# A change to a kernel

A Trainium2 kernel in raw Bass. Each change is traced through the code before it is run; then its result is given, and at the end why.

## The inputs

From the reference program:

~~~python
kernel_name = 'mk_adaln_ffn_d1_seqx_r4_7f282e'
_drawn_inputs = setup_inputs
def setup_inputs(seed: int=0):
    np.random.seed(seed)
    _w = jnp.asarray
    def _rec_inputs():
        import jax
        import jax.numpy as jnp
        _rk = jax.random.key(seed)
        x = -7.109e-05 + 0.9999 * jax.random.normal(jax.random.fold_in(_rk, 1), (32, 64, 1024), jnp.float32)
        _lenS = 64 - jax.random.randint(jax.random.fold_in(_rk, 7), (32,), 0, max(1, 64 // 4) + 1, jnp.int32)
        _lenS2 = 64 - jax.random.randint(jax.random.fold_in(_rk, 8), (32,), 0, max(1, 64 // 4) + 1, jnp.int32)
        itok_B_0_15 = jax.random.randint(jax.random.fold_in(_rk, 11), (32,), 0, 16, jnp.int32)
        return (x, itok_B_0_15)
    x, itok_B_0_15 = _rec_inputs()
    def _L0_cond_setup():
        import jax, jax.numpy as jnp
        import numpy as np
        B, C, T = (64, 64, 1024)
        S, D = (16, 64)
        key = jax.random.key(seed)
        k1, k2, k3 = jax.random.split(key, 3)
        x = jax.random.normal(k1, (B, C, T), dtype=jnp.float32)
        condition = jax.random.randint(k2, (B,), 0, S, dtype=jnp.int64)
        bound = float(np.sqrt(6.0 / C))
        weights = jax.random.uniform(k3, (S, C, D), dtype=jnp.float32, minval=-bound, maxval=bound)
        return {'x': x, 'condition': condition, 'weights': weights}
    _L0_cond_all = _L0_cond_setup()
    _L0_cond_in = {k: v for k, v in _L0_cond_all.items() if k in ('weights',)}
    del _L0_cond_all
    def _L0_ffn_setup():
        import jax, jax.numpy as jnp
        import numpy as np
        B, S, D, F = (4, 512, 1024, 4096)
        key = jax.random.key(seed)
        k = jax.random.split(key, 5)
        scale_in = 1.0 / np.sqrt(D)
        scale_out = 1.0 / np.sqrt(F)
        return {'input': jax.random.normal(k[0], (B, S, D), dtype=jnp.float32), 'inter_w': jax.random.normal(k[1], (D, F), dtype=jnp.float32) * scale_in, 'inter_b': jax.random.normal(k[2], (F,), dtype=jnp.float32) * 0.02, 'output_w': jax.random.normal(k[3], (F, D), dtype=jnp.float32) * scale_out, 'output_b': jax.random.normal(k[4], (D,), dtype=jnp.float32) * 0.02}
    _L0_ffn_all = _L0_ffn_setup()
    _L0_ffn_in = {k: v for k, v in _L0_ffn_all.items() if k in ('inter_w', 'inter_b', 'output_w', 'output_b')}
    del _L0_ffn_all
    return {'x': x, 'itok_B_0_15': itok_B_0_15, 'L0_cond_weights': _L0_cond_in['weights'], 'L0_ffn_inter_w': _L0_ffn_in['inter_w'], 'L0_ffn_inter_b': _L0_ffn_in['inter_b'], 'L0_ffn_output_w': _L0_ffn_in['output_w'], 'L0_ffn_output_b': _L0_ffn_in['output_b']}
def setup_inputs(seed=0):
    import zlib
    import numpy as np
    out = dict(_drawn_inputs(seed))
    spreads = {}
    factors = {'L0_ffn_inter_b': 5.585, 'L0_ffn_output_b': 3.976}
    for name, (base, spread) in spreads.items():
        noise = np.random.default_rng([zlib.crc32(name.encode()), seed]).standard_normal(out[name].shape)
        drawn = base * np.exp(spread * noise) if base else spread * noise
        out[name] = jnp.asarray(drawn.astype(out[name].dtype))
    for name, factor in factors.items():
        out[name] = (out[name] * factor).astype(out[name].dtype)
    return out
~~~

## The kernel

This version passes the check below. Parts that the changes do not touch are left out, as marked.

~~~python
from contextlib import ExitStack
import concourse.bass as bass
from concourse import mybir
F32 = mybir.dt.float32
F32R = mybir.dt.float32r
I32 = mybir.dt.int32
ALU = mybir.AluOpType
ACT = mybir.ActivationFunctionType
P = 128
BANK = 512
KIB = 1024
BASE = 1152
PRODUCTS = 7
FRESH = (0, 1, 5)
ROLE = (0, 1, 0, 1, 0, 1, 0)
def build(nc, x, itok, cond_w, w1, b1, w2, b2, out):
    B, C, D = x.shape
    SETS = cond_w.shape[0]
    F = w1.shape[1]
    PER = P // C
    PASSES = 2
    TILES = B // PER // PASSES
    KB = D // P
    KH = KB // 2
    GROUP = 512
    NG = F // GROUP
    PAIRS = 2 * NG
    CHUNKS = 2 * PRODUCTS
    S1STEPS = NG * CHUNKS
    S2STEPS = PAIRS * PRODUCTS
    STEPS = S1STEPS + S2STEPS
    RING = 3
    LAG = 5
    WARM = 11
    HRING = 4
    TB = 4
# ... lines 37 to 42 left out
    h_mem = nc.dram_tensor("h_mem", [PASSES, PRODUCTS, NG, P, 2 * BANK], F32, kind="Internal").ap()
    y_raw_mem = nc.dram_tensor("y_raw_mem", [KH, P, 4, BANK], F32, kind="Internal").ap()
    y_mem = nc.dram_tensor("y_mem", [PRODUCTS, P, 2, KH, BANK], F32, kind="Internal").ap()
    with ExitStack() as ctx:
        def at(name, kib, shape, dt=F32):
            return nc.alloc_sbuf_tensor_at(name, [P, *shape], dt, offset=BASE + int(kib * KIB))
        def sem(name):
            return ctx.enter_context(nc.semaphore(name))
# ... lines 51 to 56 left out
        b11 = t1_y = y_whole[2]
        b22 = y_whole[3]
        b12 = t3_y = y_whole[4]
        b21 = y_whole[5]
        t2_y = t4_y = y_whole[6]
        w1_raw = [at("w1_raw0", 112, [KB, GROUP]), at("w1_raw1", 128, [KB, GROUP])]
        c11, c12, c22, c21 = (at(n, 144 + 4 * i, [2, BANK]) for i, n in enumerate(("c11", "c12", "c22", "c21")))
        acc = at("acc", 128, [TILES, D])
        x1 = [at(f"x1_{j}", k, [D]) for j, k in enumerate((128, 132, 136, 140, 156, 216, 200, 184))]
        lhs = [at(f"lhs{i}", 160 + 4 * i, [2, BANK], F32R) for i in range(RING)]
        rhs = [at(f"rhs{i}", 172 + 4 * i, [2, BANK], F32R) for i in range(RING)]
        s4_w, s1_w, s2_w = (at(n, 172 + 4 * i, [KH, 2 * P]) for i, n in enumerate(("s4_w", "s1_w", "s2_w")))
        x0 = at("x0", 172, [TILES, D])
        y1_stage = [at(f"y1_stage{i}", 188 + 4 * i, [KB, P]) for i in range(2)]
        h_raw = [at(f"h_raw{i}", 184 + 4 * i, [2, BANK]) for i in range(HRING)]
        hs1, hs2, hs3, hs4 = (at(f"hs{i + 1}", 200 + 4 * i, [2, BANK]) for i in range(4))
        y1_in = at("y1_in", 184, [4, BANK])
        y1_out = [at(f"y1_out{i}", 192 + 4 * i, [2, BANK], F32R) for i in range(2)]
        cond_all = at("cond_all", 204, [SETS, C])[0:C]
        wdiag = at("wdiag", 208, [PASSES * TILES, P])
        b2_all = at("b2_all", 216, [D])
        b1_rows = at("b1_rows", 220, [P])
        b1_col = at("b1_col", 220.5, [F // P])
        itok_sb = at("itok_sb", 221, [B], I32)
        ones = at("ones", 96, [2 * P])
        table_ahead = at("table_ahead", 221.25, [8])
        ps = ctx.enter_context(nc.psum_tensor("ps", [P, 8, BANK], F32))
        itok_in = sem("itok_in")
        cond_in = sem("cond_in")
        b1_in = sem("b1_in")
        b2_in = sem("b2_in")
        x0_in = [sem(f"x0_in{j}") for j in range(TILES)]
        x0_half = [sem(f"x0_half{j}") for j in range(2)]
        x1_in = [sem(f"x1_in{j}") for j in range(TILES)]
        x_in = [sem(f"x_in{j}") for j in range(TILES)]
        w1_in = [[sem(f"w1_in{i}{k}") for k in range(2)] for i in range(2)]
        w2_in = {q: [sem(f"w2_in{q}{i}") for i in range(2)] for q in ("11", "12", "22", "21")}
        h_in = [sem(f"h_in{i}") for i in range(HRING)]
        y1_staged = [sem(f"y1_staged{i}") for i in range(2)]
        a11_in = sem("a11_in")
        y1_back = sem("y1_back")
        y1_kept = [sem(f"y1_kept{i}") for i in range(2)]
        y_in = [sem(f"y_in{i}") for i in range(PRODUCTS)]
        c11_kept, c21_kept, c22_kept = sem("c11_kept"), sem("c21_kept"), sem("c22_kept")
        hs_kept = [sem(f"hs_kept{i + 1}") for i in range(4)]
        out_kept = [sem(f"out_kept{i}") for i in range(5)]
        out_done, out_ended = sem("out_done"), sem("out_ended")
        ones_made = sem("ones_made")
        wdiag_zero = sem("wdiag_zero")
        picked = [sem(f"picked_{e}") for e in ("pool", "act", "dve")]
        picked1 = sem("picked1")
        s_made = [sem(f"s_made{i + 1}") for i in range(4)]
        t_made = [sem(f"t_made{i + 1}") for i in range(4)]
        cond_done = sem("cond_done")
        cond1_done = sem("cond1_done")
        step_done = sem("step_done")
        tile_done = sem("tile_done")
        kept_act = sem("kept_act")
        y1_taken = sem("y1_taken")
        y_hi = sem("y_hi")
        lhs_hi = sem("lhs_hi")
        rhs_hi = sem("rhs_hi")
        s1_copied = sem("s1_copied")
        p5_copied = sem("p5_copied")
        s2_copied = sem("s2_copied")
        c11_gelu, c12_gelu, c21_gelu, c22_gelu = (sem(f"{n}_gelu") for n in ("c11", "c12", "c21", "c22"))
        y1_hi = sem("y1_hi")
        b1_ready = sem("b1_ready")
        kept_dve = sem("kept_dve")
        y_t = sem("y_t")
        y_split = sem("y_split")
        lhs_lo = sem("lhs_lo")
        rhs_lo = sem("rhs_lo")
        c11_added, c12_added, c22_added = (sem(f"{n}_added") for n in ("c11", "c12", "c22"))
        hs_made = [sem(f"hs_made{i + 1}") for i in range(4)]
        b2_added = sem("b2_added")
        acc_added = sem("acc_added")
        y1_t = sem("y1_t")
        y1_split = sem("y1_split")
        block = ctx.enter_context(nc.Block())
        def blk(b):
            return slice(b * P, (b + 1) * P)
        def step1(h, g, c):
            return h * STEPS + g * CHUNKS + c
        def step2(h, j, q=0):
            return h * STEPS + S1STEPS + j * PAIRS + q
        def rhs_n(h, j, q=0):
            return h * S2STEPS + j * PAIRS + q
        def pair_of(j, q):
            return (q + PAIRS // 2) % PAIRS if j == PRODUCTS - 1 else q
        def bank1(h, g, role, p):
            return 4 * ((g + h) % 2) + 2 * role + p
        def bank2(h, j, tb):
            return 4 * ((ROLE[j] + h) % 2) + tb
        def w1_part(h, g, c):
            i, p = divmod(c, 2)
            raw = w1_raw[g % 2]
            lo, hi = slice(p * P, (p + 1) * P), slice((2 + p) * P, (3 + p) * P)
            return (raw[:, 0:KH, lo], s1_w[:, :, lo], s2_w[:, :, lo], s4_w[:, :, lo],
                    raw[:, 0:KH, hi], raw[:, KH:KB, lo], raw[:, KH:KB, hi])[i]
        def split1(s, part):
            return lhs[s % RING][:, part, :].rearrange("p (k f) -> p k f", k=KH)
        def w2_part(j, q):
            return (W11, W11, W11, W22, W12, W21, W21)[j][:, pair_of(j, q), :]
        def h_part(j, q):
            n = j * NG + q // 2
            return n % HRING, h_raw[n % HRING][:, q % 2, :]
        def y1_item(g, c):
            slot = 6 * (g - 1) + c // 2 - 1
            kb, i = divmod(slot, PRODUCTS + 2)
            return kb * PRODUCTS + i - 2 if 0 < g < NG - 1 and c in range(2, CHUNKS, 2) and i >= 2 else None
        BEHIND = (1, 1, 3, 3, 5, 5, 7, 9)
        def which(engine, i):
            return engine.value_load(itok_sb[0:1, i:i + 1], min_val=0, max_val=SETS - 1)
        def pick(i, number):
            j, s = divmod(i, PER)
            rows = slice(s * C, (s + 1) * C)
            return wdiag[rows, j:j + 1, rows], cond_all[:, bass.ds(number, 1), :]
        QUARTER = ((0, 0), (1, 1), (0, 1), (0, 1), (1, 1), (0, 0), (1, 0))
        ENDS = (slice(0, BANK // 2), slice(BANK // 2, BANK))
        ADDED = (2 * PRODUCTS - 1) * 2
        @block.sync
        def _(sp):
            def load_w1(h, g):
                i = g % 2
                n = h * NG + g
                if n >= 2 and g >= 2:
                    sp.wait_ge(lhs_lo, step1(h, g - 2, CHUNKS))
                for k in range(2):
                    cols = slice(0, GROUP)
                    if n == 0 and k == 0:
                        sp.dma_start(w1_raw[0][:, 0:KH, 0:2 * P], w1_v[:, 0:KH, 0:2 * P]).then_inc(a11_in, 16)
                        cols = slice(2 * P, GROUP)
                    sp.dma_start(w1_raw[i][:, k * KH:(k + 1) * KH, cols],
                                 w1_v[:, k * KH:(k + 1) * KH, g * GROUP + cols.start:g * GROUP + cols.stop]).then_inc(w1_in[i][k], 16)
            def keep(h, product, g, tile, done):
                sp.dma_start(h_mem[h, product, g], tile[:].rearrange("p b t -> p (b t)")).then_inc(done, 16)
            def keep_rest(h, g):
                n = h * NG + g + 1
                sp.wait_ge(hs_made[0], n)
                keep(h, 1, g, hs1, hs_kept[0])
                sp.wait_ge(c11_gelu, 2 * n)
                keep(h, 0, g, c11, c11_kept)
                if g == NG - 1:
                    load_h(h, HRING)
                if (h, g) == (0, 0):
                    for i in range(2):
                        sp.wait_ge(y1_staged[i], 32 * TB)
                    sp.dma_start(y1_in[:], y_raw_mem[0]).then_inc(y1_back, 16)
                sp.wait_ge(hs_made[2], n)
                keep(h, 4, g, hs3, hs_kept[2])
                sp.wait_ge(c21_gelu, 2 * n)
                keep(h, 5, g, c21, c21_kept)
                if g == NG - 1:
                    load_h(h, HRING + 1)
                sp.wait_ge(hs_made[1], n)
                keep(h, 2, g, hs2, hs_kept[1])
                sp.wait_ge(hs_made[3], n)
                keep(h, 3, g, hs4, hs_kept[3])
            def load_h(h, n):
                j, i = divmod(n, NG)
                g = (i + NG // 2) % NG if j == PRODUCTS - 1 else i
                kept = (c11_kept, hs_kept[0], hs_kept[1], hs_kept[3], hs_kept[2], c21_kept, c22_kept)[j]
                sp.wait_ge(kept, 16 * (h * NG + g + 1))
                if n >= HRING:
                    sp.wait_ge(lhs_lo, step2(h, 0, 2 * (n - HRING) + 2))
                elif h > 0:
                    sp.wait_ge(lhs_lo, step2(h - 1, PRODUCTS))
                else:
                    sp.wait_ge(y1_kept[n % 2], 16 * KH * PRODUCTS // 2)
                sp.dma_start(h_raw[n % HRING][:].rearrange("p b t -> p (b t)"), h_mem[h, j, g]).then_inc(h_in[n % HRING], 16)
            def load_w2(q, half):
                k, n = int(q[0]) - 1, int(q[1]) - 1
                tile = {"11": W11, "12": W12, "22": W22, "21": W21}[q]
                for b in range(2):
                    gs = slice(half * NG // 2, (half + 1) * NG // 2)
                    pairs = slice(half * NG + b, (half + 1) * NG, 2)
                    sp.dma_start(tile[:, pairs, :], w2_v[k, b][:, gs, n * BANK:(n + 1) * BANK]).then_inc(w2_in[q][half], 16)
            def keep_y1(item):
                kb, i = divmod(item, PRODUCTS)
                sp.wait_ge(y1_split, item + 1)
                sp.dma_start(y_mem[i][:, :, kb, :], y1_out[item % 2][:].bitcast(F32)).then_inc(y1_kept[item % 2], 16)
                if i == PRODUCTS - 1 and kb + 1 < KH:
                    sp.dma_start(y1_in[:], y_raw_mem[kb + 1]).then_inc(y1_back, 16)
            def load_x(h, j):
                sp.dma_start(acc[:, j, :], x_tok[h, :, j, :]).then_inc(x_in[j], 16)
            def store(h, j, done):
                m, n = QUARTER[j]
                cols = slice(n * BANK, (n + 1) * BANK)
                sp.dma_start(out_tok[h, :, 4 * m:4 * m + 4, cols], acc[:, 4 * m:4 * m + 4, cols]).then_inc(done, 16)
            def load_y(i):
                sp.dma_start(y[i][:].bitcast(F32), y_mem[i]).then_inc(y_in[i], 16)
# ... lines 249 to 261 left out
                n, cols = j // TB, blk(j % TB)
                for k in range(2):
                    sp.dma_start(y_raw_mem[:, :, 2 * k + n, cols].rearrange("k p t -> p k t"),
                                 y1_stage[j % 2][:, k * KH:(k + 1) * KH, :]).then_inc(y1_staged[j % 2], 16)
                if j == TB:
                    load_w1(0, 1)
            for h in range(PASSES):
                for g in range(NG):
                    if g + 1 < NG and (h, g) != (0, 0):
                        if (h, g) == (1, 0):
                            sp.wait_ge(out_kept[0], 16)
                            sp.wait_ge(out_kept[1], 16)
                        load_w1(h, g + 1)
                    if g > 0:
                        keep_rest(h, g - 1)
                    if (h, g) == (0, 2):
                        sp.dma_start(b2_all[:], b2.partition_broadcast(P)).then_inc(b2_in, 16)
                    if h == 0:
                        for c in range(CHUNKS):
                            if y1_item(g, c) is not None:
                                keep_y1(y1_item(g, c))
                    if g == NG - 1:
                        for n in range(HRING):
                            load_h(h, n)
                        sp.wait_ge(step_done, step1(h, g, 4))
                        for half in range(2):
                            load_w2("11", half)
                        sp.wait_ge(step_done, step1(h, g, 8))
                        for half in range(2):
                            load_w2("12", half)
                    sp.wait_ge(c22_gelu, 2 * (h * NG + g + 1))
                    keep(h, 6, g, c22, c22_kept)
                keep_rest(h, NG - 1)
                for n in range(HRING + 2, PRODUCTS * NG):
                    load_h(h, n)
                    if n == 6:
                        sp.wait_ge(lhs_lo, step1(h, NG - 1, CHUNKS))
                        for j in range(TB):
                            load_x(h, j)
                    if n == 7:
                        sp.wait_ge(c11_kept, 16 * (h + 1) * NG)
                        sp.wait_ge(c21_kept, 16 * (h + 1) * NG)
                        sp.wait_ge(c22_kept, 16 * (h + 1) * NG)
                        sp.wait_ge(hs_made[3], (h + 1) * NG)
                        for j in range(TB, TILES):
                            load_x(h, j)
                    if n == 8:
                        sp.wait_ge(step_done, step1(h, NG - 1, 12))
                        for half in range(2):
                            load_w2("22", half)
                    if n == 12:
                        sp.wait_ge(step_done, step1(h, NG - 1, CHUNKS))
                        for half in range(2):
                            load_w2("21", half)
                    if h == 0:
                        if n == 44:
                            sp.wait_ge(t_made[2], PAIRS)
                            sp.wait_ge(rhs_lo, rhs_n(h, 4))
                            load_y(4)
                            load_y(5)
                        if n == 46:
                            sp.wait_ge(rhs_lo, rhs_n(h, 5))
                            load_y(2)
                            load_y(3)
                        if n == 52:
                            sp.wait_ge(t_made[3], PAIRS)
                            load_y(0)
                            load_y(1)
                    if n == 45:
                        sp.wait_ge(b2_added, (h + 1) * TILES)
                        sp.wait_ge(acc_added, (h * PRODUCTS + 4) * 2)
                        store(h, 3, out_kept[0] if h == 0 else out_done)
                    if n == 47:
                        sp.wait_ge(acc_added, (h * PRODUCTS + 5) * 2)
                        store(h, 4, out_kept[2] if h == 0 else out_done)
                    if n == 54:
                        sp.wait_ge(acc_added, (h * PRODUCTS + 6) * 2)
                        store(h, 5, out_kept[1] if h == 0 else out_done)
                if h == 0:
                    sp.wait_ge(rhs_lo, rhs_n(h, 6, PAIRS // 2))
                    load_w1(1, 0)
                    m, n = QUARTER[6]
                    cols = slice(n * BANK, (n + 1) * BANK)
                    for u in range(2):
                        sp.wait_ge(acc_added, PRODUCTS * 2 - 1 + u)
                        rows = slice(4 * m + 2 * u, 4 * m + 2 * u + 2)
                        sp.dma_start(out_tok[0, :, rows, cols], acc[:, rows, cols]).then_inc(out_kept[3 + u], 16)
                    load_y(6)
            m, n = QUARTER[6]
            for tb in range(TB):
                sp.wait_ge(acc_added, ADDED + 2 + tb)
                cols = slice(n * BANK, (n + 1) * BANK) if tb < TB - 1 else ENDS[0]
                sp.dma_start(out_tok[1, :, 4 * m + tb, cols], acc[:, 4 * m + tb, cols]).then_inc(out_done, 16)
            for i in range(5):
                sp.wait_ge(out_kept[i], 16)
            sp.wait_ge(out_done, 16 * (3 + TB))
            sp.wait_ge(out_ended, 16)
        @block.gpsimd
        def _(pool):
            nc.gpsimd.memset(wdiag[0:C, :, C:P], 0.0).then_inc(wdiag_zero, 1)
            nc.gpsimd.memset(wdiag[C:P, :, 0:C], 0.0).then_inc(wdiag_zero, 1)
            pool.wait_ge(itok_in, 16)
            number = which(pool, 0)
            pool.wait_ge(cond_in, 32)
            for i in range(0, TILES * PER, 3):
                to, of = pick(i, which(pool, i) if i > 0 else number)
                nc.gpsimd.tensor_copy(to, of).then_inc(picked[0], 1)
            pool.wait_ge(picked[0], 6)
            def picks1(first_j, end_j):
                for i in range((TILES + first_j) * PER, (TILES + end_j) * PER):
                    to, of = pick(i, which(pool, i))
                    nc.gpsimd.tensor_copy(to, of).then_inc(picked1, 1)
                pool.wait_ge(picked1, end_j * PER)
            picks1(0, TILES)
            for h in range(PASSES):
                for g in range(NG):
                    n = h * NG + g
                    raw = w1_raw[g % 2]
                    a11, a12 = raw[:, 0:KH, 0:2 * P], raw[:, KH:KB, 0:2 * P]
                    a21, a22 = raw[:, 0:KH, 2 * P:4 * P], raw[:, KH:KB, 2 * P:4 * P]
                    if n == 0:
                        pool.wait_ge(a11_in, 16)
                    for k in range(2):
                        pool.wait_ge(w1_in[g % 2][k], 16 * (n // 2 + 1))
                    if (h, g) == (0, 1):
                        pool.wait_ge(y_split, 2 * PRODUCTS)
                    if g > 0:
                        pool.wait_ge(lhs_lo, step1(h, g - 1, 4))
                    elif h > 0:
                        pool.wait_ge(step_done, step2(h - 1, PRODUCTS, -2))
                    else:
                        pool.wait_ge(cond_done, KB)
                        pool.wait_ge(lhs_lo, 2)
                    nc.gpsimd.tensor_tensor(s1_w[:], a21, a22, ALU.add).then_inc(s_made[0], 1)
                    if g > 0:
                        pool.wait_ge(lhs_lo, step1(h, g - 1, 6))
                    elif h > 0:
                        pool.wait_ge(step_done, step2(h - 1, PRODUCTS, -1))
                    else:
                        pool.wait_ge(lhs_lo, 4)
                    pool.wait_ge(s_made[0], n + 1)
                    nc.gpsimd.tensor_tensor(s2_w[:], s1_w[:], a11, ALU.subtract).then_inc(s_made[1], 1)
                    if g > 0:
                        pool.wait_ge(lhs_lo, step1(h, g - 1, 8))
                    elif h > 0:
                        pool.wait_ge(step_done, step2(h - 1, PRODUCTS))
                    else:
                        pool.wait_ge(lhs_lo, 6)
                    pool.wait_ge(s_made[1], n + 1)
                    nc.gpsimd.tensor_tensor(s4_w[:], a12, s2_w[:], ALU.subtract).then_inc(s_made[3], 1)
                    nc.gpsimd.tensor_tensor(a21, a11, a21, ALU.subtract).then_inc(s_made[2], 1)
        @block.tensor
        def _(pe):
            def cond(n):
                for j in range(n * TB, (n + 1) * TB):
                    pe.wait_ge(x0_half[j] if j < 2 else x0_in[j], 16)
                    for e in range(3):
                        pe.wait_ge(picked[e], len(range(e, PER * (j + 1), 3)))
                    for kb in range(KB):
                        if j < 2 and kb == KH:
                            pe.wait_ge(x0_in[j], 16)
                        if j == TB:
                            pe.wait_ge(kept_dve if kb % 2 else kept_act, kb // 2 + 1)
                        last = nc.tensor.matmul(ps[:, kb, blk(j - n * TB)], x0[:, j, blk(kb)], wdiag[:, j, :],
                                                start=True, stop=True)
                        if j == n * TB + TB - 1:
                            last.then_inc(cond_done, 1)
            def cond1(j):
                pe.wait_ge(x1_in[j], 16)
                pe.wait_ge(picked1, PER * (j + 1))
                if j < 2:
                    pe.wait_ge(kept_act, KB)
                    pe.wait_ge(kept_dve, KB)
                else:
                    pe.wait_ge(y1_taken, 2 * (j - 1))
                for kb in range(KB):
                    last = nc.tensor.matmul(ps[:, 4 + 2 * (j % 2) + kb // KH, blk(kb % KH)], x1[j][:, blk(kb)],
                                            wdiag[:, TILES + j, :], start=True, stop=True)
                    if kb % KH == KH - 1:
                        last.then_inc(cond1_done, 1)
            def first(h, g, c):
                i, p = divmod(c, 2)
                s, n = step1(h, g, c), h * NG + g
                bank = bank1(h, g, ROLE[i], p)
                if i == 0 and g >= 2:
                    pe.wait_ge(c21_gelu, 2 * (n - 2) + p + 1)
                elif i == 0 and h > 0:
                    pe.wait_ge(acc_added, (PRODUCTS if g else PRODUCTS - 1) * 2)
                elif i == 0 and g == 0:
                    pe.wait_ge(kept_dve if p else kept_act, KH + 1)
                elif i == 0:
                    pe.wait_ge(y1_taken, 2 * TILES)
                if i == 1 and h == 0 and g == 0:
                    pe.wait_ge(kept_dve if p else kept_act, KH + 2)
                if i == 1 and g >= 2:
                    pe.wait_ge(c11_added, 2 * (n - 2) + p + 1)
# ... lines 458 to 531 left out
        def _(act):
            def y_keep(n):
                for kb in range(0, KB, 2):
                    act.wait_ge(cond_done, n * KB + kb + 1)
                    to = ((b11, b12), (b21, b22))[kb // KH][n]
                    nc.scalar.activation(to[:, kb % KH, :], ps[:, kb, :], ACT.Copy).then_inc(kept_act, 1)
            def y1_take(j):
                for k in range(2):
                    act.wait_ge(cond1_done, 2 * j + k + 1)
                    if j >= 2 and k == 0:
                        act.wait_ge(y1_staged[j % 2], 32 * (j // 2))
                    nc.scalar.activation(y1_stage[j % 2][:, k * KH:(k + 1) * KH, :].rearrange("p k t -> p (k t)"),
                                         ps[:, 4 + 2 * (j % 2) + k, :], ACT.Copy).then_inc(y1_taken, 1)
            def y_high(i):
                for u in range(2):
                    if i in (0, 3, 5):
                        act.wait_ge(kept_act, {0: u + 1, 3: KB, 5: KB}[i])
                        act.wait_ge(kept_dve, {0: u + 1, 3: KB, 5: KB}[i])
                    else:
                        act.wait_ge(y_t, 2 * (0, 1, 2, 0, 3, 0, 4)[i] + u - 1)
                    whole = (b11, t1_y, t2_y, b22, t3_y, b21, t4_y)[i]
                    half = slice(2 * u, 2 * u + 2)
                    nc.scalar.activation(y[i][:, 0, half, :], whole[:, half, :], ACT.Copy).then_inc(y_hi, 1)
            def high1(h, g, c):
                i, p = divmod(c, 2)
                s, n = step1(h, g, c), h * NG + g
                if s >= RING:
                    act.wait_ge(step_done, s - RING + 1)
                if i == 0 and n == 0:
                    act.wait_ge(a11_in, 16)
                elif i in (0, 5, 6):
                    act.wait_ge(w1_in[g % 2][i != 0], 16 * (n // 2 + 1))
                else:
                    act.wait_ge(s_made[(None, 0, 1, 3, 2)[i]], n + 1)
                nc.scalar.activation(split1(s, 0), w1_part(h, g, c), ACT.Copy).then_inc(lhs_hi, 1)
            def copy1(h, g, c, p, to, copied):
                act.wait_ge(step_done, step1(h, g, c) + 1)
                role = ROLE[c // 2]
                nc.scalar.activation(to[:, p, :], ps[:, bank1(h, g, role, p), :], ACT.Copy).then_inc(copied, 1)
            def gelu(g, m, p, tile, of, made):
                nc.scalar.activation(tile[:, p, :], of, ACT.Gelu_apprx_tanh,
                                     bias=b1_col[:, 4 * g + 2 * m + p:4 * g + 2 * m + p + 1]).then_inc(made, 1)
            def gelu_c11(h, g, p):
                act.wait_ge(c11_added, 2 * (h * NG + g) + p + 1)
                gelu(g, 0, p, c11, c11[:, p, :], c11_gelu)
            def gelu_c21(h, g, p):
                n = h * NG + g
                act.wait_ge(step_done, step1(h, g, 12 + p) + 1)
                if g > 0 and p == 0:
                    act.wait_ge(c21_kept, 16 * n)
                    act.wait_ge(hs_made[3], n)
                gelu(g, 1, p, c21, ps[:, bank1(h, g, 0, p), :], c21_gelu)
            def trail(h, g, c):
                if c == 0:
                    gelu_c11(h, g, 0)
                if c == 1:
                    gelu_c11(h, g, 1)
                    gelu_c21(h, g, 0)
                if c == 2:
                    gelu_c21(h, g, 1)
            def within(h, g, c):
                n = h * NG + g
                if (h, g, c) == (0, 0, 10):
                    act.wait_ge(b1_ready, P // 32)
                if c in (4, 5):
                    p = c - 4
                    if g > 0 and p == 0:
                        act.wait_ge(c11_kept, 16 * n)
                        act.wait_ge(hs_made[1], n)
                    if (h, g, p) == (1, 0, 0):
                        act.wait_ge(out_kept[2], 16)
                        act.wait_ge(out_kept[3], 16)
                    copy1(h, g, p, p, c11, s1_copied)
                if c in (6, 7):
                    p = c - 6
                    if g > 0 and p == 0:
                        act.wait_ge(c22_kept, 16 * n)
                    if (h, g, p) == (1, 0, 0):
                        act.wait_ge(out_kept[4], 16)
                    copy1(h, g, 2 + p, p, c22, p5_copied)
                if c in (8, 9):
                    copy1(h, g, c - 4, c - 8, c12, s2_copied)
                if c in (10, 11):
                    p = c - 10
                    act.wait_ge(c12_added, 2 * n + p + 1)
                    gelu(g, 0, p, c12, c12[:, p, :], c12_gelu)
                if c in (12, 13):
                    p = c - 12
                    act.wait_ge(c22_added, 2 * n + p + 1)
                    gelu(g, 1, p, c22, c22[:, p, :], c22_gelu)
            def high2(h, j, q):
                s, r = step2(h, j, q), (j * PAIRS + q) % RING
                pair = pair_of(j, q)
                half = pair * 2 // PAIRS
                slot, of = h_part(j, q)
                act.wait_ge(step_done, s - RING + 1)
                act.wait_ge(h_in[slot], 16 * ((h * PRODUCTS * NG + j * NG + q // 2) // HRING + 1))
                nc.scalar.activation(lhs[s % RING][:, 0, :], of, ACT.Copy).then_inc(lhs_hi, 1)
                if j == 0:
                    act.wait_ge(w2_in["11"][half], 32 * (h + 1))
                elif j == 3:
                    act.wait_ge(w2_in["22"][half], 32 * (h + 1))
                elif j == 5:
                    act.wait_ge(w2_in["21"][half], 32 * (h + 1))
                else:
                    act.wait_ge(t_made[{1: 0, 2: 1, 4: 2, 6: 3}[j]], h * PAIRS + pair + 1)
                nc.scalar.activation(rhs[r][:, 0, :], w2_part(j, q), ACT.Copy).then_inc(rhs_hi, 1)
            def y1_high(kb, i):
                item = kb * PRODUCTS + i
                if i == 0:
                    act.wait_ge(y1_back, 16 * (kb + 1))
                if i in (1, 2, 4, 6):
                    act.wait_ge(y1_t, 4 * kb + {1: 1, 2: 2, 4: 3, 6: 4}[i])
                if item >= 2:
                    act.wait_ge(y1_kept[item % 2], 16 * (item // 2))
                nc.scalar.activation(y1_out[item % 2][:, 0, :], y1_in[:, (0, 0, 0, 3, 1, 2, 2)[i], :], ACT.Copy).then_inc(y1_hi, 1)
            act.dma_start(cond_all[:, SETS // 2:SETS], cond_sets[:, SETS // 2:SETS]).then_inc(cond_in, 16)
            act.dma_start(itok_sb[0:1], itok.rearrange("(o b) -> o b", o=1)).then_inc(itok_in, 16)
            act.dma_start(b1_rows[0:F // P], b1.rearrange("(a p) -> a p", p=P)).then_inc(b1_in, 16)
            act.wait_ge(ones_made, 1)
            nc.scalar.activation(table_ahead[:, 0:1], ones[:, 0:1], ACT.Gelu_apprx_tanh)
            act.wait_ge(itok_in, 16)
            number = which(act, 1)
            act.wait_ge(cond_in, 32)
            for i in range(1, TILES * PER, 3):
                to, of = pick(i, which(act, i) if i > 1 else number)
# ... lines 658 to 682 left out
                            y1_high(*divmod(y1_item(g, c), PRODUCTS))
                for j in range(PRODUCTS):
                    for q in range(PAIRS):
                        high2(h, j, q)
                        if j == 0:
                            trail(h, NG - 1, q)
            act.wait_ge(acc_added, ADDED + TB + 2)
            act.dma_start(out_tok[1, :, TILES - 1, ENDS[1]], acc[:, TILES - 1, ENDS[1]]).then_inc(out_ended, 16)
        @block.vector
        def _(dve):
            def y_keep(n):
                for kb in range(1, KB, 2):
                    dve.wait_ge(cond_done, n * KB + kb + 1)
                    to = ((b11, b12), (b21, b22))[kb // KH][n]
                    nc.vector.tensor_copy(to[:, kb % KH, :], ps[:, kb, :]).then_inc(kept_dve, 1)
            def y_low(i):
                whole = (b11, t1_y, t2_y, b22, t3_y, b21, t4_y)[i]
                for u in range(2):
                    dve.wait_ge(y_hi, 2 * i + u + 1)
                    half = slice(2 * u, 2 * u + 2)
                    nc.vector.tensor_tensor(y[i][:, 1, half, :], whole[:, half, :], y[i][:, 0, half, :].bitcast(F32),
                                            ALU.subtract).then_inc(y_split, 1)
            def y_sum(to, a, b):
                for u in range(2):
                    half = slice(2 * u, 2 * u + 2)
                    nc.vector.tensor_tensor(to[:, half], a[:, half], b[:, half], ALU.subtract).then_inc(y_t, 1)
            def low1(h, g, c):
                s = step1(h, g, c)
                dve.wait_ge(lhs_hi, s + 1)
                nc.vector.tensor_tensor(split1(s, 1), w1_part(h, g, c), split1(s, 0).bitcast(F32),
                                        ALU.subtract).then_inc(lhs_lo, 1)
            def add1(h, g, c, p, tile, added):
                dve.wait_ge(step_done, step1(h, g, c) + 1)
                bank = bank1(h, g, ROLE[c // 2], p)
                nc.vector.tensor_tensor(tile[:, p, :], ps[:, bank, :], tile[:, p, :], ALU.add).then_inc(added, 1)
            def add_c11(h, g, p):
                dve.wait_ge(s1_copied, 2 * (h * NG + g) + p + 1)
                add1(h, g, 10 + p, p, c11, c11_added)
            def combine(to, a, b, op, made):
                nc.vector.tensor_tensor(to[:], a[:], b[:], op).then_inc(made, 1)
            def trail(h, g, c):
                n = h * NG + g + 1
                if c == 0:
                    add_c11(h, g, 1)
                    dve.wait_ge(c12_gelu, 2 * n)
                    dve.wait_ge(c22_gelu, 2 * n)
                    if n > 1:
                        dve.wait_ge(hs_kept[0], 16 * (n - 1))
                    combine(hs1, c12, c22, ALU.add, hs_made[0])
                if c == 2:
                    dve.wait_ge(c11_gelu, 2 * n)
                    if n > 1:
                        dve.wait_ge(hs_kept[2], 16 * (n - 1))
                    combine(hs3, c11, c12, ALU.subtract, hs_made[2])
                if c == 3:
                    dve.wait_ge(hs_made[0], n)
                    if n > 1:
                        dve.wait_ge(hs_kept[1], 16 * (n - 1))
                    combine(hs2, hs1, c11, ALU.subtract, hs_made[1])
                if c == 4:
                    dve.wait_ge(c21_gelu, 2 * n)
                    dve.wait_ge(hs_made[1], n)
                    if n > 1:
                        dve.wait_ge(hs_kept[3], 16 * (n - 1))
                    combine(hs4, c21, hs2, ALU.subtract, hs_made[3])
            def within(h, g, c):
                n = h * NG + g
                if c in (9, 10):
                    p = c - 9
                    dve.wait_ge(s2_copied, 2 * n + p + 1)
                    add1(h, g, 6 + p, p, c12, c12_added)
                if c in (11, 12):
                    p = c - 11
                    dve.wait_ge(p5_copied, 2 * n + p + 1)
                    add1(h, g, 8 + p, p, c22, c22_added)
                if c == 13:
                    add_c11(h, g, 0)
            def low2(h, j, q):
                s, r = step2(h, j, q), (j * PAIRS + q) % RING
                slot, of = h_part(j, q)
                dve.wait_ge(lhs_hi, s + 1)
                nc.vector.tensor_tensor(lhs[s % RING][:, 1, :], of, lhs[s % RING][:, 0, :].bitcast(F32),
                                        ALU.subtract).then_inc(lhs_lo, 1)
                dve.wait_ge(rhs_hi, rhs_n(h, j, q) + 1)
                nc.vector.tensor_tensor(rhs[r][:, 1, :], w2_part(j, q), rhs[r][:, 0, :].bitcast(F32),
                                        ALU.subtract).then_inc(rhs_lo, 1)
            def add2(h, j, u, tiles):
                m, n = QUARTER[j]
                if step2(h, j, PAIRS) == PASSES * STEPS:
                    dve.wait_ge(tile_done, (u + 1) * tiles)
                else:
                    dve.wait_ge(step_done, step2(h, j, PAIRS))
                if j < 2 and u == 0:
                    for i in range(TILES):
                        dve.wait_ge(x_in[i], 16 * (h + 1))
                rows = slice(4 * m + u * tiles, 4 * m + (u + 1) * tiles)
                banks = slice(bank2(h, j, u * tiles), bank2(h, j, u * tiles) + tiles)
                cols = slice(n * BANK, (n + 1) * BANK)
                nc.vector.tensor_tensor(acc[:, rows, cols], ps[:, banks, :], acc[:, rows, cols],
                                        ALU.add).then_inc(acc_added, 1)
            def add_b2(h, j):
                nc.vector.tensor_tensor(acc[:, j, :], acc[:, j, :], b2_all[:], ALU.add).then_inc(b2_added, 1)
            def combine_w2(h, n, pair):
                if n == 0:
                    dve.wait_ge(w2_in["12"][pair * 2 // PAIRS], 32 * (h + 1))
                if n == 1:
                    dve.wait_ge(w2_in["22"][pair * 2 // PAIRS], 32 * (h + 1))
                to, a, b = ((W11, W12, W11), (W11, W22, W11), (W12, W22, W12), (W21, W21, W11))[n]
                nc.vector.tensor_tensor(to[:, pair], a[:, pair], b[:, pair], ALU.subtract).then_inc(t_made[n], 1)
            def y1_sum(kb, n):
                to, a, b = ((0, 1, 0), (0, 3, 0), (1, 3, 1), (2, 2, 0))[n]
                if n == 0:
                    dve.wait_ge(y1_back, 16 * (kb + 1))
                if n in (1, 3):
                    dve.wait_ge(y1_t, 4 * kb + (1 if n == 1 else 3))
                nc.vector.tensor_tensor(y1_in[:, to, :], y1_in[:, a, :], y1_in[:, b, :], ALU.subtract).then_inc(y1_t, 1)
            def y1_low(kb, i):
                item = kb * PRODUCTS + i
                dve.wait_ge(y1_hi, item + 1)
                o = y1_out[item % 2]
                nc.vector.tensor_tensor(o[:, 1, :], y1_in[:, (0, 0, 0, 3, 1, 2, 2)[i], :], o[:, 0, :].bitcast(F32),
                                        ALU.subtract).then_inc(y1_split, 1)
            nc.vector.memset(ones[:], 1.0).then_inc(ones_made, 1)
            dve.wait_ge(itok_in, 16)
# ... lines 807 to 871 left out
            nc.vector.tensor_tensor(last_tile[:, ENDS[1]], ps[:, bank2(1, 6, TB - 1), ENDS[1]], last_tile[:, ENDS[1]],
                                    ALU.add).then_inc(acc_added, 1)
            for tb in range(TB - 1):
                add2(1, 6, tb, 1)
            for e, cols in enumerate(ENDS):
                dve.wait_ge(tile_done, TB + e)
                nc.vector.tensor_tensor(last_tile[:, cols], ps[:, bank2(1, 6 - e, TB - 1), cols], last_tile[:, cols],
                                        ALU.add).then_inc(acc_added, 1)
_INS = ["x", "itok_B_0_15", "L0_cond_weights", "L0_ffn_inter_w", "L0_ffn_inter_b", "L0_ffn_output_w", "L0_ffn_output_b"]
def kernel(**inputs):
# ... lines 882 to 887 left out
    for name in _INS:
        a = _np.ascontiguousarray(inputs[name])
        arrays[f"in_{name}_dram"] = a
        args.append(nc.dram_tensor(f"in_{name}_dram", a.shape, _mybir.dt.from_np(a.dtype), kind="ExternalInput").ap())
    out = nc.dram_tensor("out_dram", arrays["in_x_dram"].shape, F32, kind="ExternalOutput").ap()
# ... lines 893 to 896 left out
~~~

## The check

Each version is built for the chip and then run in the instruction-level simulator with its race detector on. The run must end, and the outputs must be finite and agree with the reference within bounds. A version can fail by a data race, a semaphore race, a deadlock, NaN or inf, wrong values, a read of memory that it has not written, or a refusal by the build. The simulator fills memory that was never written with NaN and refuses most reads of bytes that still belong to an earlier tile.

## Change 1, to the kernel above

~~~diff
--- before.py
+++ after.py
@@ -98,6 +98,7 @@
         y1_kept = [sem(f"y1_kept{i}") for i in range(2)]
         y_in = [sem(f"y_in{i}") for i in range(PRODUCTS)]
         c11_kept, c21_kept, c22_kept = sem("c11_kept"), sem("c21_kept"), sem("c22_kept")
+        c12_kept = sem("c12_kept")
         hs_kept = [sem(f"hs_kept{i + 1}") for i in range(4)]
         out_kept = [sem(f"out_kept{i}") for i in range(5)]
         out_done, out_ended = sem("out_done"), sem("out_ended")
@@ -193,8 +194,8 @@
                 sp.dma_start(h_mem[h, product, g], tile[:].rearrange("p b t -> p (b t)")).then_inc(done, 16)
             def keep_rest(h, g):
                 n = h * NG + g + 1
-                sp.wait_ge(hs_made[0], n)
-                keep(h, 1, g, hs1, hs_kept[0])
+                sp.wait_ge(c12_gelu, 2 * n)
+                keep(h, 1, g, c12, c12_kept)
                 sp.wait_ge(c11_gelu, 2 * n)
                 keep(h, 0, g, c11, c11_kept)
                 if g == NG - 1:
@@ -372,6 +373,11 @@
                     to, of = pick(i, which(pool, i))
                     nc.gpsimd.tensor_copy(to, of).then_inc(picked1, 1)
                 pool.wait_ge(picked1, end_j * PER)
+            def add_c22(h, g):
+                n = h * NG + g + 1
+                pool.wait_ge(c22_gelu, 2 * n)
+                pool.wait_ge(c12_kept, 16 * n)
+                pool.dma_start(h_mem[h, 1, g], c22[:].rearrange("p b t -> p (b t)"), accum_op=ALU.add).then_inc(hs_kept[0], 16)
             picks1(0, TILES)
             for h in range(PASSES):
                 for g in range(NG):
@@ -410,6 +416,9 @@
                     pool.wait_ge(s_made[1], n + 1)
                     nc.gpsimd.tensor_tensor(s4_w[:], a12, s2_w[:], ALU.subtract).then_inc(s_made[3], 1)
                     nc.gpsimd.tensor_tensor(a21, a11, a21, ALU.subtract).then_inc(s_made[2], 1)
+                    if g > 0:
+                        add_c22(h, g - 1)
+                add_c22(h, NG - 1)
         @block.tensor
         def _(pe):
             def cond(n):
@@ -606,10 +615,15 @@
                     p = c - 6
                     if g > 0 and p == 0:
                         act.wait_ge(c22_kept, 16 * n)
+                        act.wait_ge(hs_kept[0], 16 * n)
+                        act.wait_ge(hs_made[1], n)
                     if (h, g, p) == (1, 0, 0):
                         act.wait_ge(out_kept[4], 16)
                     copy1(h, g, 2 + p, p, c22, p5_copied)
                 if c in (8, 9):
+                    if n > 0 and c == 8:
+                        act.wait_ge(c12_kept, 16 * n)
+                        act.wait_ge(hs_made[2], n)
                     copy1(h, g, c - 4, c - 8, c12, s2_copied)
                 if c in (10, 11):
                     p = c - 10
@@ -724,21 +738,18 @@
                 n = h * NG + g + 1
                 if c == 0:
                     add_c11(h, g, 1)
-                    dve.wait_ge(c12_gelu, 2 * n)
-                    dve.wait_ge(c22_gelu, 2 * n)
-                    if n > 1:
-                        dve.wait_ge(hs_kept[0], 16 * (n - 1))
-                    combine(hs1, c12, c22, ALU.add, hs_made[0])
                 if c == 2:
                     dve.wait_ge(c11_gelu, 2 * n)
+                    dve.wait_ge(c12_gelu, 2 * n)
                     if n > 1:
                         dve.wait_ge(hs_kept[2], 16 * (n - 1))
                     combine(hs3, c11, c12, ALU.subtract, hs_made[2])
                 if c == 3:
-                    dve.wait_ge(hs_made[0], n)
+                    dve.wait_ge(hs_made[2], n)
+                    dve.wait_ge(c22_gelu, 2 * n)
                     if n > 1:
                         dve.wait_ge(hs_kept[1], 16 * (n - 1))
-                    combine(hs2, hs1, c11, ALU.subtract, hs_made[1])
+                    combine(hs2, c22, hs3, ALU.subtract, hs_made[1])
                 if c == 4:
                     dve.wait_ge(c21_gelu, 2 * n)
                     dve.wait_ge(hs_made[1], n)
~~~

### Trace

1. The diff, hunk by hunk.
 - Semaphores: `c12_kept` is new.
 - sync `keep_rest`: product 1 of `h_mem` is now stored from `c12` after `c12_gelu` reaches 2n, raising `c12_kept`. Before, it was stored from `hs1` after `hs_made[0]`, raising `hs_kept[0]`.
 - gpsimd: new `add_c22(h, g)` waits for `c22_gelu` and `c12_kept`, then adds `c22` into `h_mem[h, 1, g]` by DMA and raises `hs_kept[0]`.
 - gpsimd loop: it is called for g-1 after the sums of g, and for NG-1 after the loop.
 - scalar `within`: c == 6 gains waits on `hs_kept[0]` and `hs_made[1]`; c == 8 gains waits on `c12_kept` and `hs_made[2]`.
 - vector `trail`: `hs1` and `hs_made[0]` go. `hs3` gains a wait on `c12_gelu`. `hs2` becomes `c22 - hs3`, waiting for `hs_made[2]` and `c22_gelu`.

2. Sizes. `x` is (32, 64, 1024), so PER = 2 and TILES = 32/2/2 = 8. F = 4096 gives NG = 8 and PAIRS = 16. `c11`, `c12`, `c22`, `c21` are each [2, 512] fp32 = 4 KiB, at KiB offsets 144, 148, 152, 156.

3. Algebra. Product 1 should hold c12 + c22. The store puts c12 there and the accumulate adds c22. hs2 was c12 + c22 - c11; the new form c22 - (c11 - c12) is the same up to rounding. hs4 = c21 - hs2 is unchanged. The values agree.

4. Is the DMA legal? It is issued from gpsimd, source and destination are both fp32, 1024 elements per partition, SBUF to DRAM. The Trainium skill's DMA page ties per-element accumulate to the GpSimd path, and this one is there. The destination names each element once.

5. Is the accumulate ordered after the plain store of the same DRAM bytes? The DMA page warns that an accumulate beside another access of its bytes needs the earlier semaphore. `pool.wait_ge(c12_kept, 16 * n)` supplies it. Can a later store help fill the count? Store n+1 needs `c12_gelu` at 2(n+1), which follows the scalar wait `act.wait_ge(c12_kept, 16 * n)` at c == 8. Only one is in flight, so the count is exact.

6. Can increments of `hs_kept[0]` mix? Accumulate n+1 needs `c22_gelu` at 2(n+1). That follows `copy1` into `c22` at c == 6, behind `act.wait_ge(hs_kept[0], 16 * n)`. One is in flight at a time. The readers in `load_h` with j = 1 wait for 16(h·8+g+1) of it, hence for the sum.

7. Does a cycle form in the steady state? Take h = 0, g = 1. Pool's sums for g = 1 wait for `lhs_lo` from group 0, `w1_in` and `y_split`. Then `add_c22(0, 0)` waits for `c22_gelu` >= 2, made at c 12 and 13 of group 0, and for `c12_kept` >= 16, from the first store of `keep_rest(0, 0)`. Sync gets there after `load_w1(0, 2)`, whose wait is skipped for g < 2 or needs only group 0's `lhs_lo`. None of these needs scalar's c == 6 in group 1. A middle group, g = 4, is the same with `c22_gelu` >= 8 and `c12_kept` >= 64. The scalar waits on `hs_made[1]` and `hs_made[2]` concern vector trails at c 3 and 2, ahead of c 6 and 8. The scalar main loop is partly left out, but c == 4 already waits for `hs_made[1]` at the same n. No cycle appears.

8. Is `c12` or `c22` overwritten too early within the groups? `copy1` into `c22` for group n+1 now waits for `c22_kept`, `hs_kept[0]` and `hs_made[1]`, covering the store, the accumulate and the hs2 read. `copy1` into `c12` waits for `c12_kept` and `hs_made[2]`, covering store and hs3. These are closed for the scalar writes.

9. Who else writes those bytes? `acc = at("acc", 128, [TILES, D])` is 8 rows of 4 KiB, KiB 128 to 160. Row 4 is `c11`, row 5 is `c12`, row 6 is `c22`, row 7 is `c21`. Sync fills rows 4 to 7 by `load_x(h, j)` when n == 7.

10. The waits before those loads are `c11_kept`, `c21_kept` and `c22_kept` at 16·8(h+1), and `hs_made[3]` at 8(h+1). For h = 0 that is 128, 128, 128 and 8. Previously `c12` had no DMA reader, and `hs_made[3]` followed the vector reads of both tiles. Now the last-group readers include the `c12` store and the accumulate out of `c22`, whose completions are `c12_kept` = 128 and `hs_kept[0]` = 128.

11. Is either completion implied by another wait? `hs_made[3]` = 8 follows `hs_made[1]`, `hs_made[2]`, the gelus, and `hs_kept[3]`, `hs_kept[1]` and `hs_kept[2]` at earlier counts; none includes the two new ones. `c22_kept` counts only product 6's own store of `c22`. `load_h(0, 7)` is j = 0, i = 7, waiting for `c11_kept` 128 and `lhs_lo` at step2(0, 0, 8), neither of which covers the accumulate. The first `load_h` needing `hs_kept[0]` = 128 is n = 15 (j = 1, i = 7), eight loads after. Scalar's waits for 128 come only at h = 1, g = 0.

12. So the DMA that writes `acc[:, 6, :]` and the accumulate that reads `c22` touch KiB 152 to 156 with nothing between them. They are issued by different engines. The write of `acc[:, 5, :]` and the store from `c12` share sync's queue, but the DMA page says completion there is not FIFO and the same queue does not order two DMAs. Both pairs recur at h = 1 with count 256.

13. Remaining places. `hs1` is unread in the printed lines and nothing printed waits for `hs_made[0]`. `hs3` reads `c12`, and `hs2` reads `c22`, before c 6 of the next group. Left-out lines cannot add a wait to the sync stretch of step 10, which is printed whole.

14. Forecast: the build and dataflow hold, and the missing order exists on every schedule because no wait chain covers it. The race detector should report the `acc` loads against the new DMA reads of `c22` or `c12`, at the end of the first pass. Wrong values would follow only if the timing actually overlapped.

Verdict before the run: it fails with a data race (chance of passing: 5 in 100).

### Result

The version failed with a data race.

~~~text
RaceCondition: Single-core race (core 0)
WRITE(acc_71) without proper synchronization with prior op READ(c22_69) that updates hs_kept1 to 128, but this WRITE only waited on hs_kept1 >= 112. Both are SDMA packets (numbered per (queue, engine) ring, over the whole run, in the order their producers registered them): prior is packets on SWDGE queue 0 (qPoolDynamic) engines 0,1,2,3,4,5,6,7,8,9,10,11,12,13,14,15 (#7 on engine 0); current is packets on HWDGE queue of SP (qSPDynamicHW) engines 0,1,2,3,4,5,6,7,8,9,10,11,12,13,14,15 (#163 on engine 0): different DMA queues, and nothing but a waited semaphore orders packets across queues. Remed [cut]
Prior Instruction I-1413 :  PL DMACopy wait:S[c12_kept]>=128 out=[dt.float32@h_mem_set+1966080:[[1024, 128], [1, 1024]]] in=[dt.float32@c22_69_set:[[1024, 128], [1, 1024]]] queue=qPoolDynamic mode=Copy oob_is_err=True cce_op=AluOpType.add single_packet=False ant_dge_precooked=False  update:S[hs_kept1]+=16
Current Instruction I-401 :  SP DMACopy out=[dt.float32@acc_71_set+6144:[[8192, 128], [1, 1024]]] in=[dt.float32@in_x_dram_set+786432:[[1024, 128], [1, 1024]]] queue=qSPDynamicHW mode=Copy oob_is_err=True cce_op=AluOpType.bypass single_packet=False ant_dge_precooked=True  update:S[x_in6]+=16
~~~

## Trying a fix

Steps 10 to 12 found it: I-401 writes `acc[:, 6, :]` (offset 6144, x_in6) while I-1413 may read `c22`; hs_kept1, that is `hs_kept[0]`, was waited to 112, not 128. The n == 7 block must wait for it and `c12_kept`, before either row is loaded.

~~~diff
--- before.py
+++ after.py
@@ -304,4 +304,6 @@
                         sp.wait_ge(c21_kept, 16 * (h + 1) * NG)
                         sp.wait_ge(c22_kept, 16 * (h + 1) * NG)
+                        sp.wait_ge(c12_kept, 16 * (h + 1) * NG)
+                        sp.wait_ge(hs_kept[0], 16 * (h + 1) * NG)
                         sp.wait_ge(hs_made[3], (h + 1) * NG)
                         for j in range(TB, TILES):
~~~

At 128 and 256 both DMA reads of the last group have completed before rows 5 and 6 are loaded, in each pass. No cycle should arise: sync has already issued the `c12` store and waited for the last `c22_gelu`, and gpsimd's last accumulate needs only those. Through the later output stores the wait also orders the second pass's `c22` writes at g = 0. The remaining risk is a second fault in left-out lines, such as a wait for `hs_made[0]`. Chance of passing: 88 in 100.

The patched version passed the check.

The pass confirms that holding the row 6 load until `hs_kept[0]` reaches 128 and 256 closes the race without deadlock; the patched version was not run on a chip.

"The n == 7 block must wait for it and `c12_kept`": the second wait is already implied, since gpsimd waits for it before each accumulate.

"needs only those": the last accumulate also stands behind gpsimd's sums for g = 7.

Rows 4 and 7 now wait too, although neither new DMA reads their bytes.

## Why change 1 failed

The deciding rule is in the Trainium skill's DMA page: the ordering a kernel author has between two DMAs is the completion semaphore, waited for in full, and `c22_kept` counts the product 6 store alone.

Before the change product 1 was stored from `hs1`, and the extra reader of `c22` was the vector `combine`, ahead of `hs_made[3]`.

On a chip the `x` load may land before the accumulate has read `c22`, spoiling product 1.

The trace in hindsight. The forecast was right. Steps 9 and 10, and what steps 11 and 12 say of `c22` against row 6, decided it.

Step 12 overreaches for the `c12` pair. The page's rule that one queue does not order two DMAs concerns a later DMA reading what an earlier one writes. Here the earlier DMA only reads, and within one queue of one DMA engine a later write comes after an earlier read; across engines nothing is ordered.

The result names only `c22` against row 6. Row 5 is loaded before it and drew no report, so the `c12` half of the finding is not confirmed. The patched version waits for `c12_kept` too, so its pass does not settle that half.

Steps 6, 8 and 11 overlook that scalar's wait on `hs_kept[0]` at c == 6 stands under `if g > 0 and p == 0`. At h = 1, g = 0 it is skipped, so scalar never waits for `hs_kept[0]` at exactly 128; its `c12_kept` wait at c == 8 does run there. In the failing version the last accumulate of pass 0 is ordered before that group's `copy1` into `c22` by sync's `load_h(0, 15)`, which feeds the second stage that `out_kept[4]` follows.

Step 7 leaned on a partly left-out scalar loop; the patched version's pass shows that no deadlock arises.

To carry over. When a vector read of a tile is replaced by a DMA read on another queue, find every later writer of those bytes under any alias, here `acc` over `c22`, and check that its waits cover, directly or through a chain of other waits, the completion of the last such DMA before it.
